# Vector engine placed under manual order in the batched two-layer graph-attention kernel, with the per-slot work re-sequenced to match

A Trainium2 kernel in Tile, reviewed for correctness before it was run.

## The reference

~~~python
import numpy as np
import jax
import jax.numpy as jnp
def _softmax(x, axis=-1):
    return jax.nn.softmax(x, axis=axis)
def _gelu(x):
    return jax.nn.gelu(x, approximate=True)
def _silu(x):
    return jax.nn.silu(x)
def _sigmoid(x):
    return jax.nn.sigmoid(x)
def _layernorm(x, axis=-1, eps=1e-5):
    m = jnp.mean(x, axis=axis, keepdims=True)
    v = jnp.var(x, axis=axis, keepdims=True)
    return (x - m) / jnp.sqrt(v + eps)
def _scatter_add(tgt, idx, src, axis=0):
    return tgt.at[idx].add(src)
def _segment_sum(src, seg, n):
    return jax.ops.segment_sum(src, seg, n)
kernel_name = 'mk_adj_seq_d2_adj_512_bb131c'
def setup_inputs(seed: int = 0):
    np.random.seed(seed)
    _w = jnp.asarray
    def _rec_inputs():
        import jax
        import jax.numpy as jnp
        _gk = jax.random.key(seed)
        x = -0.0002928 + 1 * jax.random.normal(jax.random.fold_in(_gk, 1), (32, 512, 512), jnp.float32)
        _a = jax.random.bernoulli(jax.random.fold_in(_gk, 2), 0.03125, (32, 512, 512))
        _a = jnp.logical_or(_a, jnp.swapaxes(_a, -1, -2))
        _a = jnp.logical_or(_a, jnp.eye(512, dtype=bool))
        _af = _a.astype(jnp.float32)
        _af = _af / jnp.maximum(_af.sum(-1, keepdims=True), 1.0)
        adj = _af
        return x, adj
    x, adj = _rec_inputs()
    def _L0_gnn_setup():
        import jax, jax.numpy as jnp
        import numpy as np
        B, N, D, H = (8, 1024, 512, 8)
        DK = D // H
        LN_EPS = 1e-05
        ADJ_MIN = 1e-08
        def _layer_norm(x, gamma, beta):
            mu = jnp.mean(x, axis=-1, keepdims=True)
            var = jnp.mean(jnp.square(x - mu), axis=-1, keepdims=True)
            return (x - mu) * jax.lax.rsqrt(var + LN_EPS) * gamma + beta
        key = jax.random.key(seed)
        ks = jax.random.split(key, 12)
        x = jax.random.normal(ks[0], (B, N, D), dtype=jnp.float32)
        adj = jax.random.uniform(ks[1], (B, N, N), dtype=jnp.float32)
        adj = adj / jnp.sum(adj, axis=-1, keepdims=True)
        s = 1.0 / np.sqrt(D)
        Wq = jax.random.normal(ks[2], (D, D), dtype=jnp.float32) * s
        bq = jnp.zeros((D,), dtype=jnp.float32)
        Wk = jax.random.normal(ks[3], (D, D), dtype=jnp.float32) * s
        bk = jnp.zeros((D,), dtype=jnp.float32)
        Wv = jax.random.normal(ks[4], (D, D), dtype=jnp.float32) * s
        bv = jnp.zeros((D,), dtype=jnp.float32)
        Wo = jax.random.normal(ks[5], (D, D), dtype=jnp.float32) * s
        bo = jnp.zeros((D,), dtype=jnp.float32)
        gamma = jnp.ones((D,), dtype=jnp.float32)
        beta = jnp.zeros((D,), dtype=jnp.float32)
        return {'x': x, 'adj': adj, 'Wq': Wq, 'bq': bq, 'Wk': Wk, 'bk': bk, 'Wv': Wv, 'bv': bv, 'Wo': Wo, 'bo': bo, 'gamma': gamma, 'beta': beta}
    _L0_gnn_all = _L0_gnn_setup()
    _L0_gnn_in = {k: v for k, v in _L0_gnn_all.items() if k in ('Wq', 'bq', 'Wk', 'bk', 'Wv', 'bv', 'Wo', 'bo', 'gamma', 'beta', )}
    del _L0_gnn_all
    def _L1_gnn_setup():
        import jax, jax.numpy as jnp
        import numpy as np
        BS, N, H = (8, 2048, 512)
        NEG_INF = -1000000000.0
        LEAKY_SLOPE = 0.01
        key = jax.random.key(seed)
        ks = jax.random.split(key, 8)
        feats = jax.random.normal(ks[0], (BS, N, H), dtype=jnp.float32)
        adj = jax.random.randint(ks[1], (BS, N, N), 0, 2).astype(jnp.float32)
        adj = jnp.maximum(adj, jnp.eye(N, dtype=jnp.float32)[None])
        s = 1.0 / np.sqrt(H)
        return {'feats': feats, 'adj_mat': adj, 'fc_w': jax.random.normal(ks[2], (H, H), dtype=jnp.float32) * s, 'fc_b': jax.random.normal(ks[3], (H,), dtype=jnp.float32) * s, 'q_w': jax.random.normal(ks[4], (1, H), dtype=jnp.float32) * s, 'q_b': jax.random.normal(ks[5], (1,), dtype=jnp.float32) * s, 'k_w': jax.random.normal(ks[6], (1, H), dtype=jnp.float32) * s, 'k_b': jax.random.normal(ks[7], (1,), dtype=jnp.float32) * s}
    _L1_gnn_all = _L1_gnn_setup()
    _L1_gnn_in = {k: v for k, v in _L1_gnn_all.items() if k in ('fc_w', 'fc_b', 'q_w', 'q_b', 'k_w', 'k_b', )}
    del _L1_gnn_all
    return {
        "x": x,
        "adj": adj,
        "L0_gnn_Wq": _L0_gnn_in["Wq"],
        "L0_gnn_bq": _L0_gnn_in["bq"],
        "L0_gnn_Wk": _L0_gnn_in["Wk"],
        "L0_gnn_bk": _L0_gnn_in["bk"],
        "L0_gnn_Wv": _L0_gnn_in["Wv"],
        "L0_gnn_bv": _L0_gnn_in["bv"],
        "L0_gnn_Wo": _L0_gnn_in["Wo"],
        "L0_gnn_bo": _L0_gnn_in["bo"],
        "L0_gnn_gamma": _L0_gnn_in["gamma"],
        "L0_gnn_beta": _L0_gnn_in["beta"],
        "L1_gnn_fc_w": _L1_gnn_in["fc_w"],
        "L1_gnn_fc_b": _L1_gnn_in["fc_b"],
        "L1_gnn_q_w": _L1_gnn_in["q_w"],
        "L1_gnn_q_b": _L1_gnn_in["q_b"],
        "L1_gnn_k_w": _L1_gnn_in["k_w"],
        "L1_gnn_k_b": _L1_gnn_in["k_b"],
    }
def reference(x, adj, L0_gnn_Wq, L0_gnn_bq, L0_gnn_Wk, L0_gnn_bk, L0_gnn_Wv, L0_gnn_bv, L0_gnn_Wo, L0_gnn_bo, L0_gnn_gamma, L0_gnn_beta, L1_gnn_fc_w, L1_gnn_fc_b, L1_gnn_q_w, L1_gnn_q_b, L1_gnn_k_w, L1_gnn_k_b):
    import jax
    import jax.numpy as jnp
    def _L0_gnn_ref(x, adj, Wq, bq, Wk, bk, Wv, bv, Wo, bo, gamma, beta):
        import jax, jax.numpy as jnp
        import numpy as np
        B, N, D, H = (8, 1024, 512, 8)
        DK = D // H
        LN_EPS = 1e-05
        ADJ_MIN = 1e-08
        def _layer_norm(x, gamma, beta):
            mu = jnp.mean(x, axis=-1, keepdims=True)
            var = jnp.mean(jnp.square(x - mu), axis=-1, keepdims=True)
            return (x - mu) * jax.lax.rsqrt(var + LN_EPS) * gamma + beta
        b, n, d = x.shape
        q = (x @ Wq.T + bq).reshape(b, n, H, DK).transpose(0, 2, 1, 3)
        k = (x @ Wk.T + bk).reshape(b, n, H, DK).transpose(0, 2, 1, 3)
        v = (x @ Wv.T + bv).reshape(b, n, H, DK).transpose(0, 2, 1, 3)
        logits = jnp.einsum('bhqd,bhkd->bhqk', q, k) / np.sqrt(DK)
        logits = logits + jnp.log(jnp.clip(adj, ADJ_MIN, None))[:, None, :, :]
        attn = jax.nn.softmax(logits, axis=-1)
        out = jnp.einsum('bhqk,bhkd->bhqd', attn, v)
        out = out.transpose(0, 2, 1, 3).reshape(b, n, d)
        out = out @ Wo.T + bo
        return _layer_norm(x + out, gamma, beta)
    def _L1_gnn_ref(feats, adj_mat, fc_w, fc_b, q_w, q_b, k_w, k_b):
        import jax, jax.numpy as jnp
        import numpy as np
        BS, N, H = (8, 2048, 512)
        NEG_INF = -1000000000.0
        LEAKY_SLOPE = 0.01
        feat_proj = jnp.einsum('bnh,oh->bno', feats, fc_w) + fc_b
        q = jnp.einsum('bnh,oh->bno', feat_proj, q_w) + q_b
        k = jnp.einsum('bnh,oh->bno', feat_proj, k_w) + k_b
        logits = q + jnp.swapaxes(k, 2, 1)
        masked = logits + (1.0 - adj_mat) * NEG_INF
        masked = jnp.where(masked >= 0, masked, LEAKY_SLOPE * masked)
        atten = jax.nn.softmax(masked, axis=-1)
        out = jnp.einsum('bnm,bmh->bnh', atten, feat_proj)
        return out + feats
    x = _L0_gnn_ref(x, adj, L0_gnn_Wq, L0_gnn_bq, L0_gnn_Wk, L0_gnn_bk, L0_gnn_Wv, L0_gnn_bv, L0_gnn_Wo, L0_gnn_bo, L0_gnn_gamma, L0_gnn_beta)
    x = _L1_gnn_ref(x, adj, L1_gnn_fc_w, L1_gnn_fc_b, L1_gnn_q_w, L1_gnn_q_b, L1_gnn_k_w, L1_gnn_k_b)
    return x
~~~

## The kernel before

This version passed the check below.

~~~python
from contextlib import ExitStack
import concourse.bass as bass
import concourse.tile as tile
from concourse import mybir
from concourse.bass import ts
from concourse.masks import make_identity
from concourse._compat import with_exitstack
FP = mybir.dt.float32
I32 = mybir.dt.int32
AF = mybir.ActivationFunctionType
ALU = mybir.AluOpType
AX = mybir.AxisListType
PE = mybir.EngineType.PE
P = 128
HEADS = 8
LN_EPS = 1e-5
ADJ_MIN = 1e-8
NEG_INF = -1e9
LEAKY_SLOPE = 0.01
SUM_MIN, SUM_MAX = 1e-17, 1e17
@with_exitstack
def kernel_body(
    ctx: ExitStack,
    tc: tile.TileContext,
    x: bass.AP,
    adj: bass.AP,
    wqT: bass.AP,
    wkT: bass.AP,
    wvT: bass.AP,
    woT: bass.AP,
    fcT: bass.AP,
    bq: bass.AP,
    bk: bass.AP,
    bv: bass.AP,
    bo: bass.AP,
    gamma: bass.AP,
    beta: bass.AP,
    fc_b: bass.AP,
    q_w: bass.AP,
    k_w: bass.AP,
    q_b: bass.AP,
    k_b: bass.AP,
    out: bass.AP,
):
    nc = tc.nc
    B, N, D = x.shape
    DK = D // HEADS
    NC = N // P
    DC = D // P
    NPAIR = HEADS // 2
    SCALE = 1.0 / (DK ** 0.5)
    assert 2 * DK == P and N == 512 and D == 512
    const = ctx.enter_context(tc.tile_pool(name="const", bufs=1))
    nc.scalar.preload_act_table_set("natural_log_exp_and_others")
    ident = const.tile([P, P], FP, name="ident")
    make_identity(nc, ident)
    ones = const.tile([P, P], FP, name="ones")
    nc.gpsimd.memset(ones, 1.0)
    eps = const.tile([P, 1], FP, name="eps")
    nc.gpsimd.memset(eps, LN_EPS)
    seen = const.tile([P, 2 * B + 1], FP, name="seen")
    def load_weight(w, name):
        w_sb = const.tile([P, DC, D], FP, name=name)
        nc.sync.dma_start(out=w_sb, in_=w.rearrange("(c p) o -> p c o", p=P))
        return w_sb
    def load_row(pool, v, name):
        v_sb = pool.tile([P, v.shape[0]], FP, name=name)
        nc.sync.dma_start(out=v_sb, in_=v.partition_broadcast(P))
        return v_sb
    def load_col(pool, v, name):
        v_sb = pool.tile([P, DC], FP, name=name)
        nc.sync.dma_start(out=v_sb, in_=v)
        return v_sb
    def load_b(dst, src):
        nc.sync.dma_start(out=dst, in_=src.rearrange("(c p) d -> p c d", p=P))
    BL = 32
    def load_blocks(dst, src):
        for j in range(P // BL):
            nc.sync.dma_start(
                out=dst[j * BL : (j + 1) * BL, :, :].rearrange("r t (m f) -> r t m f", f=BL),
                in_=src.rearrange("(m r) (t j f) -> j r t m f", r=BL, j=P // BL, f=BL)[j],
            )
    def spread_blocks(dst, src):
        for i in range(P // BL):
            for j in range(P // BL):
                nc.sync.dma_start(
                    out=dst[j * BL : (j + 1) * BL, i, :].rearrange("r (m f) -> r m f", f=BL),
                    in_=src[i * BL : (i + 1) * BL, :, :].rearrange(
                        "r c (t q f) -> q r (c t) f", q=P // BL, f=BL)[j],
                )
    K = {}
    def load_first_constants():
        K["wq"] = load_weight(wqT, "wq")
        K["bq"] = load_col(const, bq, "bq")
        nc.vector.tensor_scalar_mul(K["bq"], K["bq"], SCALE)
        K["wk"] = load_weight(wkT, "wk")
        K["bk"] = load_col(const, bk, "bk")
        K["wv"] = load_weight(wvT, "wv")
    def load_constants():
        K["wo"] = load_weight(woT, "wo")
        K["fc"] = load_weight(fcT, "fc")
        K["bo"] = load_row(const, bo, "bo")
        K["gamma"] = load_row(const, gamma, "gamma")
        K["cc"] = load_row(const, beta, "cc")
        K["q0"] = load_row(const, q_b, "q0")
        K["k0"] = load_row(const, k_b, "k0")
        for name in ("uq", "uk"):
            K[name] = const.tile([P, D], FP, name=name)
    def fold_units(psum, scratch):
        rows, more = scratch
        fcb, qw, kw, junk = (rows[:, i, :] for i in range(4))
        diag = [more[:, 0, :], more[:, 1, :]]
        bvc, gc, bc, part0, part1, col0, col1 = (
            more[:, 2, 4 * i : 4 * i + 4] for i in range(7)
        )
        extra = more[:, 2, 32:34]
        for row, vec in ((fcb, fc_b), (qw, q_w), (kw, k_w)):
            nc.sync.dma_start(out=row, in_=vec.partition_broadcast(P))
        with nc.allow_non_contiguous_dma("three vectors"):
            for col, vec in ((bvc, bv), (gc, gamma), (bc, beta)):
                nc.sync.dma_start(out=col, in_=vec.rearrange("(c p) -> p c", p=P))
        def row_times(col, w, name):
            ps = psum.tile([P, D], FP, tag="m", name=f"ps_{name}")
            for c in range(DC):
                nc.tensor.matmul(
                    ps, col[:, c : c + 1].to_broadcast([P, P]), w[:, c, :],
                    start=(c == 0), stop=(c == DC - 1),
                )
            return ps
        vectors = (
            (qw, col0, part0, diag[0], "uq", K["q0"]),
            (kw, col1, part1, diag[1], "uk", K["k0"]),
        )
        def bias():
            nc.vector.tensor_add(K["bo"], K["bo"], row_times(bvc, K["wo"], "bvwo"))
            for w, col, _, _, _, _ in vectors:
                for c in range(DC):
                    nc.vector.scalar_tensor_tensor(
                        junk, K["fc"][:, c, :], 1.0, w, ALU.mult, ALU.mult,
                        accum_out=col[:, c : c + 1],
                    )
        def offset():
            nc.vector.tensor_add(K["cc"], K["cc"], row_times(bc, K["fc"], "bfc"))
            nc.vector.tensor_add(K["cc"], K["cc"], fcb)
            for w, col, part, dg, _, b0 in vectors:
                nc.vector.tensor_mul(part, col, bc)
                nc.vector.scalar_tensor_tensor(
                    junk, fcb, 1.0, w, ALU.mult, ALU.mult, accum_out=extra[:, 1:2]
                )
                nc.vector.tensor_add(b0, b0, extra[:, 1:2])
                nc.vector.tensor_mul(col, col, gc)
                for c in range(DC):
                    nc.vector.tensor_scalar_mul(dg[:, ts(c, P)], ident, col[:, c : c + 1])
            for c in range(DC):
                nc.vector.tensor_scalar_mul(
                    K["fc"][:, c, :], K["fc"][:, c, :], gc[:, c : c + 1]
                )
        def spread():
            for _, _, part, dg, name, b0 in vectors:
                ps = psum.tile([P, D], FP, tag="m", name=f"ps_{name}")
                nc.tensor.matmul(ps, ones, dg, start=True, stop=True)
                nc.vector.tensor_copy(K[name], ps)
                ps = psum.tile([P, D], FP, tag="m", name=f"ps_{name}_part")
                nc.tensor.matmul(ps[:, :DC], ones, part, start=True, stop=True)
                nc.vector.tensor_reduce(extra[:, 0:1], ps[:, :DC], AX.X, ALU.add)
                nc.vector.tensor_add(b0, b0, extra[:, 0:1])
        return [bias, offset, spread]
    def transpose_units(src, dst, psum, evict, name):
        units = []
        for i in range(4):
            def unit(i=i):
                pt = psum.tile([P, 512], FP, tag="m", name=f"pt_{name}_{i}")
                for c in range(4):
                    nc.tensor.transpose(pt[:, ts(c, P)], src[:, c, ts(i, P)], ident)
                evict(dst[:, i, :], pt)
            units.append(unit)
        return units
    def product(ps, lhs, rhs):
        for i in range(4):
            nc.tensor.matmul(ps, lhs(i), rhs(i), start=(i == 0), stop=(i == 3))
    def v_units(s, psum, name):
        def unit(c):
            pv = psum.tile([P, D], FP, tag="m", name=f"pv_{name}_{c}")
            product(pv, lambda i: s["xT"][:, i, ts(c, P)], lambda i: K["wv"][:, i, :])
            nc.scalar.copy(s["v"][:, c, :], pv)
        return [lambda c=c: unit(c) for c in range(NC)]
    def qk_units(s, p, qT, kT, psum, name):
        def unit(w, b, to, scale, what):
            ps = psum.tile([P, N], FP, tag="m", name=f"p{what}_{name}_{p}")
            product(ps, lambda i: w[:, i, ts(p, P)], lambda i: s["xT"][:, i, :])
            nc.scalar.activation(to, ps, AF.Identity, bias=b[:, p : p + 1], scale=scale)
        return [
            lambda: unit(K["wq"], K["bq"], qT, SCALE, "q"),
            lambda: unit(K["wk"], K["bk"], kT, 1.0, "k"),
        ]
    def wo_units(s, psum, small, name):
        s["mv"] = small.tile([P, NC, 2], FP, tag="mv", name=f"mv_{name}")
        def unit(c):
            n = s["n"][:, c, :]
            pw = psum.tile([P, D], FP, tag="m", name=f"pw_{name}_{c}")
            product(pw, lambda i: s["oT"][i][:, ts(c, P)], lambda i: K["wo"][:, i, :])
            nc.vector.tensor_add(n, pw, n)
            st = small.tile([P, 6], FP, tag="st", name=f"st_{name}_{c}")
            nc.vector.bn_stats(st, n)
            nc.vector.bn_aggr(s["mv"][:, c, :], st)
        return [lambda c=c: unit(c) for c in range(NC)]
    def normalise(s, small, work, name):
        mean, var = s["mv"][:, :, 0], s["mv"][:, :, 1]
        rstd = small.tile([P, NC], FP, tag="rstd", name=f"rstd_{name}")
        t = small.tile([P, NC], FP, tag="rt", name=f"rt_{name}")
        nc.scalar.activation(rstd, var, AF.Ln, bias=eps)
        nc.scalar.activation(rstd, rstd, AF.Exp, scale=-0.5)
        nc.vector.tensor_mul(t, rstd, rstd)
        nc.vector.scalar_tensor_tensor(t, var, LN_EPS, t, ALU.add, ALU.mult)
        nc.vector.tensor_scalar(t, t, -0.5, 1.5, ALU.mult, ALU.add)
        nc.vector.tensor_mul(rstd, rstd, t)
        s["q"] = small.tile([P, NC], FP, tag="q", name=f"q_{name}")
        s["k"] = small.tile([P, NC], FP, tag="k", name=f"k_{name}")
        for c in range(NC):
            n = s["n"][:, c, :]
            nc.vector.tensor_scalar(
                n, n, mean[:, c : c + 1], rstd[:, c : c + 1], ALU.subtract, ALU.mult
            )
            for u, to in ((K["uk"], s["k"]), (K["uq"], s["q"])):
                junk = work.tile([P, D], FP, tag="junk", name=f"junk_{name}_{c}")
                nc.vector.scalar_tensor_tensor(
                    junk, n, 1.0, u, ALU.mult, ALU.mult, accum_out=to[:, c : c + 1]
                )
        nc.vector.tensor_scalar_add(s["k"], s["k"], K["k0"])
        nc.vector.tensor_scalar_add(s["q"], s["q"], K["q0"])
    def spread_k(s, work, dram, name):
        d = dram.tile([NC, P], FP, tag="dk", name=f"dk_{name}")
        with nc.allow_non_contiguous_dma("one column per tile of rows"):
            nc.sync.dma_start(out=d.rearrange("c p -> p c"), in_=s["k"])
        s["kb"] = work.tile([P, NC, P], FP, tag="kb", name=f"kb_{name}")
        nc.sync.dma_start(
            out=s["kb"], in_=d.unsqueeze(0).to_broadcast([P, NC, P])
        )
    def weigh(s, small, name):
        kb = s["kb"].rearrange("p c m -> p (c m)")
        e = s["e"]
        nc.vector.tensor_scalar(e, e, 1.0, -NEG_INF, ALU.subtract, ALU.mult)
        s["r"] = small.tile([P, NC], FP, tag="r", name=f"r_{name}")
        for c in range(NC):
            ec = e[:, c, :]
            nc.vector.scalar_tensor_tensor(ec, kb, s["q"][:, c : c + 1], ec, ALU.add, ALU.add)
            nc.vector.scalar_tensor_tensor(ec, ec, LEAKY_SLOPE, ec, ALU.mult, ALU.max)
            nm = small.tile([P, 1], FP, tag="nm", name=f"nm_{name}_{c}")
            nc.vector.tensor_reduce(nm, ec, AX.X, ALU.max, negate=True)
            nc.scalar.activation(ec, ec, AF.Exp, bias=nm, accum_out=s["r"][:, c : c + 1])
        nc.vector.reciprocal(s["r"], s["r"])
    def residual(s):
        def over(row):
            return row.unsqueeze(1).to_broadcast([P, NC, D])
        nc.vector.tensor_mul(s["yb"], s["n"], over(K["gamma"]))
        nc.vector.tensor_add(s["yb"], s["yb"], over(K["cc"]))
    def z_units(s, psum, name):
        def unit(d):
            pz = psum.tile([P, N], FP, tag="m", name=f"pz_{name}_{d}")
            product(pz, lambda i: s["n"][:, i, ts(d, P)], lambda i: s["eT"][:, i, :])
            nc.scalar.copy(s["zT"][:, d, :], pz)
        return [lambda d=d: unit(d) for d in range(DC)]
    def out_units(s, dst, psum, work, name):
        def unit(c):
            pg = psum.tile([P, D], FP, tag="m", name=f"pg_{name}_{c}")
            product(pg, lambda i: s["zT"][:, i, ts(c, P)], lambda i: K["fc"][:, i, :])
            o = work.tile([P, D], FP, tag="o", name=f"o_{name}_{c}", bufs=2)
            nc.scalar.activation(o, pg, AF.Copy, scale=s["r"][:, c : c + 1])
            nc.vector.tensor_add(o, o, s["yb"][:, c, :])
            nc.sync.dma_start(out=dst[ts(c, P), :], in_=o)
        return [lambda c=c: unit(c) for c in range(NC)]
    def fast(ctx):
        io = ctx.enter_context(tc.tile_pool(name="io", bufs=1))
        act = ctx.enter_context(tc.tile_pool(name="act", bufs=1))
        small = ctx.enter_context(tc.tile_pool(name="small", bufs=4))
        ps_s = ctx.enter_context(tc.tile_pool(name="ps_s", bufs=2, space=bass.MemoryType.PSUM))
        ps_o = ctx.enter_context(tc.tile_pool(name="ps_o", bufs=1, space=bass.MemoryType.PSUM))
        ps_m = ctx.enter_context(tc.tile_pool(name="ps_m", bufs=3, space=bass.MemoryType.PSUM))
        dram = ctx.enter_context(tc.tile_pool(name="dram", bufs=2, space=bass.MemoryType.DRAM))
        S = [dict() for _ in range(B)]
        def load_x(b):
            s = S[b]
            if b == 0:
                s["n"] = act.tile([P, NC, D], FP, tag="n", name=f"n_{b}")
                load_b(s["n"], x[b])
            else:
                s["x"] = io.tile([P, DC, N], FP, tag="x", name=f"x_{b}")
                load_blocks(s["x"], x[b])
        def load_a(b):
            s = S[b]
            s["a"] = io.tile([P, NC, N], FP, tag="a", name=f"a_{b}")
            load_blocks(s["a"], adj[b])
        def load_again(b):
            s = S[b]
            if b == B - 1:
                s["n"] = io.tile([P, NC, D], FP, tag="x", name=f"n_{b}")
            elif b > 0:
                s["n"] = act.tile([P, NC, D], FP, tag="n", name=f"n_{b}")
            if b > 0:
                load_b(s["n"], x[b])
            if b < B - 1:
                s["e"] = act.tile([P, NC, N], FP, tag="L1", name=f"e_{b}", bufs=2)
                load_b(s["e"], adj[b])
            for c in range(NC):
                nc.gpsimd.tensor_add(s["n"][:, c, :], s["n"][:, c, :], K["bo"])
        def load_last_e():
            s = S[B - 1]
            s["e"] = io.tile([P, NC, N], FP, tag="a", name=f"e_{B - 1}")
            load_b(s["e"], adj[B - 1])
        def transposes(dst, src):
            return [
                lambda c=c: nc.vector.transpose(dst[:, c, :], src[:, c, :]) for c in range(4)
            ]
        def xT(b):
            s = S[b]
            s["xT"] = act.tile([P, DC, N], FP, tag="xT", name=f"xT_{b}")
            if b == 0:
                return transpose_units(s["n"], s["xT"], ps_m, nc.scalar.copy, f"x_{b}")
            return transposes(s["xT"], s["x"])
        def cT(b):
            s = S[b]
            s["cT"] = act.tile([P, NC, N], FP, tag="cT", name=f"cT_{b}", bufs=2)
            return transposes(s["cT"], s["a"])
        def v(b):
            s = S[b]
            s["v"] = act.tile([P, NC, D], FP, tag="v", name=f"v_{b}", bufs=2)
            return v_units(s, ps_m, b)
        def qk(b, p):
            s = S[b]
            s["qT", p] = act.tile([P, N], FP, tag="qT", name=f"qT_{b}_{p}", bufs=2)
            s["kT", p] = act.tile([P, N], FP, tag="kT", name=f"kT_{b}_{p}", bufs=2)
            return qk_units(s, p, s["qT", p], s["kT", p], ps_m, b)
        def score(b, p, kc):
            s = S[b]
            sc = ps_s.tile([P, 2, N], FP, tag="s", name=f"sc_{b}_{p}_{kc}")
            for j in range(2):
                rows = slice(j * DK, (j + 1) * DK)
                nc.tensor.matmul(
                    sc[:, j, :], s["kT", p][rows, ts(kc, P)], s["qT", p][rows, :],
                    start=True, stop=True,
                )
            at = act.tile([P, 2, N], FP, tag="at", name=f"at_{b}_{p}_{kc}", bufs=6)
            nc.scalar.activation(at, sc, AF.Exp)
            nc.vector.scalar_tensor_tensor(
                at, s["cT"][:, kc, :].unsqueeze(1).to_broadcast([P, 2, N]), ADJ_MIN, at,
                ALU.max, ALU.mult,
            )
            s["at", p, kc] = at
        def first_sum(b, p):
            s = S[b]
            s["as", p] = act.tile([P, 2, N], FP, tag="as", name=f"as_{b}_{p}", bufs=2)
            nc.vector.tensor_add(s["as", p], s["at", p, 0], s["at", p, 1])
        def last_sums(b, p):
            s = S[b]
            for kc in range(2, NC):
                nc.vector.tensor_add(s["as", p], s["as", p], s["at", p, kc])
        def values(b, p):
            s = S[b]
            s.setdefault("oT", [None] * NPAIR)
            def part(half):
                if half == 0:
                    s["po", p] = ps_o.tile([P, N], FP, tag="po", name=f"po_{b}_{p}")
                for kc in (2 * half, 2 * half + 1):
                    for j in range(2):
                        h = 2 * p + j
                        nc.tensor.matmul(
                            s["po", p][j * DK : (j + 1) * DK, :],
                            s["v"][:, kc, h * DK : (h + 1) * DK],
                            s["at", p, kc][:, j, :],
                            start=(kc == 0), stop=(kc == NC - 1),
                        )
                if half == 1:
                    s["oT"][p] = act.tile([P, N], FP, tag="oT", name=f"oT_{b}_{p}", bufs=6)
                    nc.scalar.copy(s["oT"][p], s["po", p])
            return [lambda: part(0), lambda: part(1)]
        def divide(b, p):
            s = S[b]
            ps = ps_m.tile([P, N], FP, tag="m", name=f"ps_{b}_{p}")
            for h in range(4):
                nc.tensor.matmul(
                    ps[h * BL : (h + 1) * BL, :], ones[:, :BL], s["as", p + h // 2][:, h % 2, :],
                    start=True, stop=True,
                )
            r = act.tile([P, N], FP, tag="r", name=f"r_{b}_{p}", bufs=1)
            nc.scalar.copy(r, ps)
            m = 4 * N // P
            d0 = dram.tile([4, N], FP, tag="d0", name=f"d0_{b}_{p}")
            nc.sync.dma_start(out=d0, in_=r.rearrange("(h r) n -> h r n", r=BL)[:, 0, :])
            c = small.tile([P, 2, m], FP, tag="c", name=f"c_{b}_{p}")
            nc.sync.dma_start(out=c[:, 0, :], in_=d0.rearrange("h (a m) -> (h a) m", m=m))
            i = 2 * b + p // 2
            nc.vector.tensor_scalar(c[:, 1, :], c[:, 0, :], SUM_MAX, None, ALU.is_le)
            nc.vector.scalar_tensor_tensor(
                c[:, 1, :], c[:, 0, :], SUM_MIN, c[:, 1, :], ALU.is_ge, ALU.mult,
                accum_out=seen[:, i : i + 1],
            )
            nc.vector.reciprocal(c[:, 0, :], c[:, 0, :])
            d1 = dram.tile([P, m], FP, tag="d1", name=f"d1_{b}_{p}")
            nc.sync.dma_start(out=d1, in_=c[:, 0, :])
            s["R", p] = act.tile([P, 2, N], FP, tag="R", name=f"R_{b}_{p}")
            d1 = d1.rearrange("(k j a) m -> j k (a m)", k=2, j=2)
            for j in range(2):
                nc.sync.dma_start(
                    out=s["R", p][j * DK : (j + 1) * DK, :, :],
                    in_=d1[j].unsqueeze(0).to_broadcast([DK, 2, N]),
                )
        def scale(b, p):
            s = S[b]
            for k in range(2):
                oT = s["oT"][p + k]
                nc.vector.tensor_mul(oT, oT, s["R", p][:, k, :])
        def divide_here(b, p):
            s = S[b]
            ps = ps_m.tile([P, N], FP, tag="m", name=f"ps_{b}_{p}")
            for j in range(2):
                nc.tensor.matmul(
                    ps[j * DK : (j + 1) * DK, :], ones[:, :DK], s["as", p][:, j, :],
                    start=True, stop=True,
                )
            i = 2 * B - 1 + p % 2
            r = act.tile([P, N], FP, tag="r", name=f"rs_{b}_{p}", bufs=1)
            R = act.tile([P, 2, N], FP, tag="R", name=f"t_{b}_{p}")
            t, junk = R[:, 0, :], R[:, 1, :]
            nc.scalar.activation(r, ps, AF.Ln)
            nc.scalar.activation(r, r, AF.Exp, scale=-1.0)
            nc.vector.tensor_mul(t, ps, r)
            nc.vector.scalar_tensor_tensor(
                junk, ps, SUM_MAX, t, ALU.is_le, ALU.mult, accum_out=seen[:, i : i + 1]
            )
            nc.vector.scalar_tensor_tensor(t, t, 2.0, r, ALU.subtract, ALU.mult)
            oT = s["oT"][p]
            nc.vector.scalar_tensor_tensor(oT, oT, -1.0, t, ALU.mult, ALU.mult)
        def z(b):
            s = S[b]
            s["zT"] = act.tile([P, DC, N], FP, tag="L1", name=f"zT_{b}", bufs=2)
            return z_units(s, ps_m, b)
        def eT(b):
            s = S[b]
            s["eT"] = act.tile([P, NC, N], FP, tag="L1", name=f"eT_{b}", bufs=2)
            if b == B - 1:
                return transpose_units(s["e"], s["eT"], ps_m, nc.scalar.copy, f"e_{b}")
            eP = s["eP"].rearrange("p q (c t f) -> p t c q f", c=NC, f=BL)
            return [lambda t=t: nc.vector.transpose(
                s["eT"][:, t, :].rearrange("p (c q f) -> p c q f", c=NC, f=BL), eP[:, t]
            ) for t in range(NC)]
        def find_range():
            low = const.tile([P, 2], FP, name="low")
            g = seen[:, : 2 * B - 1]
            nc.vector.tensor_scalar(g, g, 4 * N // P - 0.5, None, ALU.is_ge)
            nc.vector.tensor_reduce(low[:, 0:1], g, AX.X, ALU.min)
            t = seen[:, 2 * B - 1 :]
            nc.vector.tensor_scalar_add(t, t, -float(N))
            nc.vector.tensor_mul(t, t, t)
            nc.vector.tensor_scalar(t, t, 0.25, None, ALU.is_le)
            nc.vector.tensor_reduce(low[:, 1:2], t, AX.X, ALU.min)
            pf = ps_m.tile([P, 512], FP, tag="m", name="pf")
            nc.tensor.transpose(pf[:2, :P], low, ident)
            least = const.tile([2, 1], FP, name="least")
            nc.vector.tensor_reduce(least, pf[:2, :P], AX.X, ALU.min)
            one = ps_m.tile([P, 512], FP, tag="m", name="one")
            nc.tensor.transpose(one[:1, :2], least, ident[:2, :2])
            bad = const.tile([1, 1], FP, name="bad")
            nc.vector.tensor_reduce(bad, one[:1, :2], AX.X, ALU.min)
            flag = const.tile([1, 1], I32, name="flag")
            nc.vector.tensor_scalar(flag, bad, -1.0, 1.0, ALU.mult, ALU.add)
            return flag
        def slot(b, p):
            nonlocal rest
            last, nxt = b - 1, b + 1
            def between(long, short):
                n, m, units = len(long), len(short), []
                for i, u in enumerate(long):
                    units.append(u)
                    units += short[i * m // n : (i + 1) * m // n]
                return units
            behind = None
            if p == 0:
                one = []
                if last >= 0:
                    one = values(last, 3) + [lambda: divide(last, 2)]
                    behind = lambda: scale(last, 2)
                two = qk(b, 1)
                three = []
                if b >= 2:
                    two = between(two, eT(b - 2))
                    three = z(b - 2)
            if p == 1:
                one = values(b, 0)
                two = qk(b, 2)
                three = wo_units(S[last], ps_m, small, last) if last >= 0 else [bias]
            if p == 2:
                if last >= 0:
                    normalise(S[last], small, act, last)
                    spread_k(S[last], act, dram, last)
                one = values(b, 1) + [lambda: divide(b, 0)]
                behind = lambda: scale(b, 0)
                two = qk(b, 3)
                three = []
                if b >= 2:
                    three = out_units(S[b - 2], out[b - 2], ps_m, act, b - 2)
                if nxt < B:
                    three = between(three, xT(nxt)) if three else xT(nxt)
                if b == 0:
                    three = [offset] + three
                if b == B - 1 and b >= 2:
                    three, rest = three[:2], three[2:]
            if p == 3:
                one = values(b, 2)
                if b == B - 1:
                    one = one + [lambda: divide_here(b, 2)]
                two = qk(nxt, 0) if nxt < B else []
                if last >= 0:
                    two = two[:1] + [lambda: layer1(last)] + two[1:]
                if b == 0:
                    two = two + [spread]
                if b == B - 1 and b >= 2:
                    two = rest + two
                if nxt < B:
                    two = between(two, cT(nxt))
                three = v(nxt) if nxt < B else []
            for kc in (0, 1):
                score(b, p, kc)
            for u in one:
                u()
            for kc in (2, 3):
                score(b, p, kc)
            for u in two[:1]:
                u()
            first_sum(b, p)
            for u in two[1:]:
                u()
            if behind:
                behind()
            for u in three:
                u()
            last_sums(b, p)
        def layer1(b):
            s = S[b]
            weigh(s, small, b)
            if b < B - 1:
                s["eP"] = io.tile([P, NC, N], FP, tag="a", name=f"eP_{b}")
                spread_blocks(s["eP"], s["e"])
            s["yb"] = act.tile([P, NC, D], FP, tag="yb", name=f"yb_{b}")
            residual(s)
        load_x(0)
        load_first_constants()
        load_a(0)
        load_constants()
        for u in xT(0) + qk(0, 0) + v(0) + cT(0):
            u()
        bias, offset, spread = fold_units(
            ps_m,
            (
                act.tile([P, 4, 512], FP, tag="L1", name="fold_rows", bufs=2),
                act.tile([P, 4, 512], FP, tag="yb", name="fold_more"),
            ),
        )
        rest = []
        for b in range(B):
            for p in range(NPAIR):
                if p == 0 and b + 1 < B:
                    load_x(b + 1)
                if p == 1 and b + 1 < B:
                    load_a(b + 1)
                if p == 1 and b >= 1:
                    load_again(b - 1)
                slot(b, p)
        last = B - 1
        load_again(last)
        for u in values(last, 3) + [lambda: divide_here(last, 3)]:
            u()
        for u in wo_units(S[last], ps_m, small, last):
            u()
        normalise(S[last], small, act, last)
        spread_k(S[last], act, dram, last)
        if last >= 1:
            for u in eT(last - 1) + [load_last_e] + z(last - 1):
                u()
        layer1(last)
        if last >= 1:
            for u in out_units(S[last - 1], out[last - 1], ps_m, act, last - 1):
                u()
        for u in eT(last):
            u()
        flag = find_range()
        for u in z(last) + out_units(S[last], out[last], ps_m, act, last):
            u()
        return flag
    def general(ctx, b):
        act = ctx.enter_context(tc.tile_pool(name="g_act", bufs=1))
        small = ctx.enter_context(tc.tile_pool(name="g_small", bufs=2))
        ps_s = ctx.enter_context(tc.tile_pool(name="g_ps_s", bufs=1, space=bass.MemoryType.PSUM))
        ps_m = ctx.enter_context(tc.tile_pool(name="g_ps_m", bufs=2, space=bass.MemoryType.PSUM))
        dram = ctx.enter_context(tc.tile_pool(name="g_dram", bufs=1, space=bass.MemoryType.DRAM))
        def tile3(name):
            return act.tile([P, 4, 512], FP, name=f"g_{name}")
        def of(t):
            return t[bass.ds(b, 1)].rearrange("o n d -> (o n) d")
        s = {k: tile3(k) for k in ("n", "a", "e", "xT", "v", "yb", "eT", "zT")}
        load_b(s["n"], of(x))
        load_b(s["a"], of(adj))
        load_b(s["e"], of(adj))
        units = transpose_units(s["n"], s["xT"], ps_m, nc.scalar.copy, "gx")
        units += v_units(s, ps_m, "g")
        for u in units:
            u()
        for c in range(NC):
            nc.gpsimd.tensor_add(s["n"][:, c, :], s["n"][:, c, :], K["bo"])
        s["oT"] = []
        for p in range(NPAIR):
            qT = act.tile([P, N], FP, tag="qT", name=f"g_qT_{p}")
            kT = act.tile([P, N], FP, tag="kT", name=f"g_kT_{p}")
            for u in qk_units(s, p, qT, kT, ps_m, "g"):
                u()
            att = act.tile([P, 2, NC, N], FP, tag="att", name=f"g_att_{p}")
            for c in range(NC):
                sc = ps_s.tile([P, 2, N], FP, tag="s", name=f"g_sc_{p}_{c}")
                for j in range(2):
                    rows = slice(j * DK, (j + 1) * DK)
                    nc.tensor.matmul(
                        sc[:, j, :], qT[rows, ts(c, P)], kT[rows, :], start=True, stop=True
                    )
                nmax = small.tile([P, 2], FP, tag="nmax", name=f"g_nmax_{p}_{c}")
                nc.vector.tensor_reduce(nmax, sc, AX.X, ALU.max, negate=True)
                rsum = small.tile([P, 2], FP, tag="rsum", name=f"g_rsum_{p}_{c}")
                for j in range(2):
                    at = att[:, j, c, :]
                    nc.scalar.activation(at, sc[:, j, :], AF.Exp, bias=nmax[:, j : j + 1])
                    nc.vector.scalar_tensor_tensor(
                        at, s["a"][:, c, :], ADJ_MIN, at, ALU.max, ALU.mult,
                        accum_out=rsum[:, j : j + 1],
                    )
                nc.vector.reciprocal(rsum, rsum)
                for j in range(2):
                    at = att[:, j, c, :]
                    nc.vector.tensor_scalar_mul(at, at, rsum[:, j : j + 1])
            po = ps_m.tile([P, N], FP, tag="po", name=f"g_po_{p}", bufs=1)
            for j in range(2):
                for kc in range(NC):
                    pt = ps_m.tile([P, N], FP, tag="m", name=f"g_pa_{p}_{j}_{kc}")
                    for c in range(NC):
                        nc.tensor.transpose(pt[:, ts(c, P)], att[:, j, c, ts(kc, P)], ident)
                    atT = act.tile([P, N], FP, tag="atT", name=f"g_atT_{p}_{j}_{kc}", bufs=2)
                    nc.scalar.copy(atT, pt)
                    h = 2 * p + j
                    nc.tensor.matmul(
                        po[j * DK : (j + 1) * DK, :], s["v"][:, kc, h * DK : (h + 1) * DK], atT,
                        start=(kc == 0), stop=(kc == NC - 1),
                    )
            oT = act.tile([P, N], FP, tag="oT", name=f"g_oT_{p}", bufs=NPAIR)
            nc.vector.tensor_copy(oT, po)
            s["oT"].append(oT)
        for u in wo_units(s, ps_m, small, "g"):
            u()
        normalise(s, small, act, "g")
        spread_k(s, act, dram, "g")
        weigh(s, small, "g")
        residual(s)
        units = transpose_units(s["e"], s["eT"], ps_m, nc.scalar.copy, "ge")
        units += z_units(s, ps_m, "g") + out_units(s, of(out), ps_m, act, "g")
        for u in units:
            u()
    with ExitStack() as inner, tc.manual_schedule(engines={PE}):
        flag = fast(inner)
    again = nc.values_load(flag[0:1, 0:1], min_val=0, max_val=1,
                           skip_runtime_bounds_check_because="it is 0 or 1 by its making")
    with tc.If(again > 0):
        with tc.For_i(0, B, 1) as b, ExitStack() as inner:
            general(inner, b)
def kernel(**inputs):
    import numpy as _np
    import concourse.bacc as _bacc
    import concourse.tile as _tile
    from concourse import mybir as _mybir
    from concourse.bass_utils import run_bass_kernel_spmd as _run
    g = {name: _np.asarray(a) for name, a in inputs.items()}
    d = g["x"].shape[-1]
    laid = {
        "x": g["x"],
        "adj": g["adj"],
        "wqT": g["L0_gnn_Wq"].T,
        "wkT": g["L0_gnn_Wk"].T,
        "wvT": g["L0_gnn_Wv"].T,
        "woT": g["L0_gnn_Wo"].T,
        "fcT": g["L1_gnn_fc_w"].T,
        "bq": g["L0_gnn_bq"].reshape(d // P, P).T,
        "bk": g["L0_gnn_bk"].reshape(d // P, P).T,
        "bv": g["L0_gnn_bv"],
        "bo": g["L0_gnn_bo"],
        "gamma": g["L0_gnn_gamma"],
        "beta": g["L0_gnn_beta"],
        "fc_b": g["L1_gnn_fc_b"],
        "q_w": g["L1_gnn_q_w"].reshape(d),
        "k_w": g["L1_gnn_k_w"].reshape(d),
        "q_b": g["L1_gnn_q_b"],
        "k_b": g["L1_gnn_k_b"],
    }
    nc = _bacc.Bacc("TRN2", target_bir_lowering=False, num_devices=1)
    arrays, args = {}, []
    for name, a in laid.items():
        a = _np.ascontiguousarray(a)
        arrays[f"in_{name}_dram"] = a
        args.append(nc.dram_tensor(f"in_{name}_dram", a.shape, _mybir.dt.from_np(a.dtype), kind="ExternalInput").ap())
    args.append(nc.dram_tensor("out_0_dram", g["x"].shape, FP, kind="ExternalOutput").ap())
    with _tile.TileContext(nc) as tc:
        kernel_body(tc, *args)
    r = _run(nc, [arrays], core_ids=[0])
    return r.results[0]["out_0_dram"]
~~~

## The change

The main path now fixes the Vector engine's instruction order as well as the TensorEngine's, by `tc.manual_schedule(engines={PE, DVE})`. To make code order a good execution order, larger helpers are split: `score` from `factors`, `divide` from `divided`, `normalise` from `dots`, `mask` and `invert` out of `weigh`, and `layer1` into `softmax` and `rest_of_layer1`. `slot` is rewritten as one explicit sequence, so that Vector work waiting on DMA round trips or on ScalarE sits well after its producer. The arithmetic is meant to stay the same.

~~~diff
--- before.py
+++ after.py
@@ -10,8 +10,9 @@
 AF = mybir.ActivationFunctionType
 ALU = mybir.AluOpType
 AX = mybir.AxisListType
 PE = mybir.EngineType.PE
+DVE = mybir.EngineType.DVE
 P = 128
 HEADS = 8
 LN_EPS = 1e-5
 ADJ_MIN = 1e-8
@@ -48,9 +49,9 @@
     NC = N // P
     DC = D // P
     NPAIR = HEADS // 2
     SCALE = 1.0 / (DK ** 0.5)
-    assert 2 * DK == P and N == 512 and D == 512
+    assert 2 * DK == P and N == 512 and D == 512 and B >= 2
     const = ctx.enter_context(tc.tile_pool(name="const", bufs=1))
     nc.scalar.preload_act_table_set("natural_log_exp_and_others")
     ident = const.tile([P, P], FP, name="ident")
     make_identity(nc, ident)
@@ -213,15 +214,18 @@
         nc.vector.tensor_mul(t, rstd, rstd)
         nc.vector.scalar_tensor_tensor(t, var, LN_EPS, t, ALU.add, ALU.mult)
         nc.vector.tensor_scalar(t, t, -0.5, 1.5, ALU.mult, ALU.add)
         nc.vector.tensor_mul(rstd, rstd, t)
-        s["q"] = small.tile([P, NC], FP, tag="q", name=f"q_{name}")
-        s["k"] = small.tile([P, NC], FP, tag="k", name=f"k_{name}")
         for c in range(NC):
             n = s["n"][:, c, :]
             nc.vector.tensor_scalar(
                 n, n, mean[:, c : c + 1], rstd[:, c : c + 1], ALU.subtract, ALU.mult
             )
+    def dots(s, small, work, name):
+        s["q"] = small.tile([P, NC], FP, tag="q", name=f"q_{name}")
+        s["k"] = small.tile([P, NC], FP, tag="k", name=f"k_{name}")
+        for c in range(NC):
+            n = s["n"][:, c, :]
             for u, to in ((K["uk"], s["k"]), (K["uq"], s["q"])):
                 junk = work.tile([P, D], FP, tag="junk", name=f"junk_{name}_{c}")
                 nc.vector.scalar_tensor_tensor(
                     junk, n, 1.0, u, ALU.mult, ALU.mult, accum_out=to[:, c : c + 1]
@@ -235,20 +239,23 @@
         s["kb"] = work.tile([P, NC, P], FP, tag="kb", name=f"kb_{name}")
         nc.sync.dma_start(
             out=s["kb"], in_=d.unsqueeze(0).to_broadcast([P, NC, P])
         )
+    def mask(s):
+        e = s["e"]
+        nc.vector.tensor_scalar(e, e, 1.0, -NEG_INF, ALU.subtract, ALU.mult)
     def weigh(s, small, name):
         kb = s["kb"].rearrange("p c m -> p (c m)")
         e = s["e"]
-        nc.vector.tensor_scalar(e, e, 1.0, -NEG_INF, ALU.subtract, ALU.mult)
         s["r"] = small.tile([P, NC], FP, tag="r", name=f"r_{name}")
         for c in range(NC):
             ec = e[:, c, :]
             nc.vector.scalar_tensor_tensor(ec, kb, s["q"][:, c : c + 1], ec, ALU.add, ALU.add)
             nc.vector.scalar_tensor_tensor(ec, ec, LEAKY_SLOPE, ec, ALU.mult, ALU.max)
             nm = small.tile([P, 1], FP, tag="nm", name=f"nm_{name}_{c}")
             nc.vector.tensor_reduce(nm, ec, AX.X, ALU.max, negate=True)
             nc.scalar.activation(ec, ec, AF.Exp, bias=nm, accum_out=s["r"][:, c : c + 1])
+    def invert(s):
         nc.vector.reciprocal(s["r"], s["r"])
     def residual(s):
         def over(row):
             return row.unsqueeze(1).to_broadcast([P, NC, D])
@@ -340,21 +347,24 @@
                     start=True, stop=True,
                 )
             at = act.tile([P, 2, N], FP, tag="at", name=f"at_{b}_{p}_{kc}", bufs=6)
             nc.scalar.activation(at, sc, AF.Exp)
-            nc.vector.scalar_tensor_tensor(
-                at, s["cT"][:, kc, :].unsqueeze(1).to_broadcast([P, 2, N]), ADJ_MIN, at,
-                ALU.max, ALU.mult,
-            )
             s["at", p, kc] = at
-        def first_sum(b, p):
-            s = S[b]
-            s["as", p] = act.tile([P, 2, N], FP, tag="as", name=f"as_{b}_{p}", bufs=2)
-            nc.vector.tensor_add(s["as", p], s["at", p, 0], s["at", p, 1])
-        def last_sums(b, p):
-            s = S[b]
-            for kc in range(2, NC):
-                nc.vector.tensor_add(s["as", p], s["as", p], s["at", p, kc])
+        def factors(b, p, half):
+            s = S[b]
+            kcs = (2 * half, 2 * half + 1)
+            for kc in kcs:
+                at = s["at", p, kc]
+                nc.vector.scalar_tensor_tensor(
+                    at, s["cT"][:, kc, :].unsqueeze(1).to_broadcast([P, 2, N]), ADJ_MIN, at,
+                    ALU.max, ALU.mult,
+                )
+            if half == 0:
+                s["as", p] = act.tile([P, 2, N], FP, tag="as", name=f"as_{b}_{p}", bufs=2)
+                nc.vector.tensor_add(s["as", p], s["at", p, 0], s["at", p, 1])
+            else:
+                for kc in kcs:
+                    nc.vector.tensor_add(s["as", p], s["as", p], s["at", p, kc])
         def values(b, p):
             s = S[b]
             s.setdefault("oT", [None] * NPAIR)
             def part(half):
@@ -387,8 +397,13 @@
             d0 = dram.tile([4, N], FP, tag="d0", name=f"d0_{b}_{p}")
             nc.sync.dma_start(out=d0, in_=r.rearrange("(h r) n -> h r n", r=BL)[:, 0, :])
             c = small.tile([P, 2, m], FP, tag="c", name=f"c_{b}_{p}")
             nc.sync.dma_start(out=c[:, 0, :], in_=d0.rearrange("h (a m) -> (h a) m", m=m))
+            s["c", p] = c
+        def divided(b, p):
+            s = S[b]
+            c = s["c", p]
+            m = 4 * N // P
             i = 2 * b + p // 2
             nc.vector.tensor_scalar(c[:, 1, :], c[:, 0, :], SUM_MAX, None, ALU.is_le)
             nc.vector.scalar_tensor_tensor(
                 c[:, 1, :], c[:, 0, :], SUM_MIN, c[:, 1, :], ALU.is_ge, ALU.mult,
@@ -463,92 +478,92 @@
             nc.vector.tensor_reduce(bad, one[:1, :2], AX.X, ALU.min)
             flag = const.tile([1, 1], I32, name="flag")
             nc.vector.tensor_scalar(flag, bad, -1.0, 1.0, ALU.mult, ALU.add)
             return flag
-        def slot(b, p):
-            nonlocal rest
-            last, nxt = b - 1, b + 1
-            def between(long, short):
-                n, m, units = len(long), len(short), []
-                for i, u in enumerate(long):
-                    units.append(u)
-                    units += short[i * m // n : (i + 1) * m // n]
-                return units
-            behind = None
-            if p == 0:
-                one = []
-                if last >= 0:
-                    one = values(last, 3) + [lambda: divide(last, 2)]
-                    behind = lambda: scale(last, 2)
-                two = qk(b, 1)
-                three = []
-                if b >= 2:
-                    two = between(two, eT(b - 2))
-                    three = z(b - 2)
-            if p == 1:
-                one = values(b, 0)
-                two = qk(b, 2)
-                three = wo_units(S[last], ps_m, small, last) if last >= 0 else [bias]
-            if p == 2:
-                if last >= 0:
-                    normalise(S[last], small, act, last)
-                    spread_k(S[last], act, dram, last)
-                one = values(b, 1) + [lambda: divide(b, 0)]
-                behind = lambda: scale(b, 0)
-                two = qk(b, 3)
-                three = []
-                if b >= 2:
-                    three = out_units(S[b - 2], out[b - 2], ps_m, act, b - 2)
-                if nxt < B:
-                    three = between(three, xT(nxt)) if three else xT(nxt)
-                if b == 0:
-                    three = [offset] + three
-                if b == B - 1 and b >= 2:
-                    three, rest = three[:2], three[2:]
-            if p == 3:
-                one = values(b, 2)
-                if b == B - 1:
-                    one = one + [lambda: divide_here(b, 2)]
-                two = qk(nxt, 0) if nxt < B else []
-                if last >= 0:
-                    two = two[:1] + [lambda: layer1(last)] + two[1:]
-                if b == 0:
-                    two = two + [spread]
-                if b == B - 1 and b >= 2:
-                    two = rest + two
-                if nxt < B:
-                    two = between(two, cT(nxt))
-                three = v(nxt) if nxt < B else []
-            for kc in (0, 1):
-                score(b, p, kc)
-            for u in one:
-                u()
-            for kc in (2, 3):
-                score(b, p, kc)
-            for u in two[:1]:
-                u()
-            first_sum(b, p)
-            for u in two[1:]:
-                u()
-            if behind:
-                behind()
-            for u in three:
-                u()
-            last_sums(b, p)
-        def layer1(b):
+        def softmax(b):
             s = S[b]
             weigh(s, small, b)
             if b < B - 1:
                 s["eP"] = io.tile([P, NC, N], FP, tag="a", name=f"eP_{b}")
                 spread_blocks(s["eP"], s["e"])
+        def rest_of_layer1(b):
+            s = S[b]
             s["yb"] = act.tile([P, NC, D], FP, tag="yb", name=f"yb_{b}")
             residual(s)
+            invert(s)
+        def run(units):
+            for u in units:
+                u()
+        def slot(b, p):
+            nonlocal rest
+            last, nxt = b - 1, b + 1
+            for kc in (0, 1):
+                score(b, p, kc)
+            if p == 0 and last >= 0:
+                run(values(last, 3))
+                divide(last, 2)
+            if p > 0:
+                run(values(b, p - 1))
+            if p == 2:
+                divide(b, 0)
+            factors(b, p, 0)
+            if p == 2 and last >= 0:
+                normalise(S[last], small, act, last)
+            if p == 3:
+                scale(b, 0)
+                if b == B - 1:
+                    divide_here(b, 2)
+            for kc in (2, 3):
+                score(b, p, kc)
+            factors(b, p, 1)
+            if p < 3:
+                run(qk(b, p + 1))
+            elif nxt < B:
+                run(qk(nxt, 0))
+            if p == 0:
+                if last >= 0:
+                    divided(last, 2)
+                if b >= 2:
+                    run(eT(b - 2))
+                if nxt < B:
+                    load_a(nxt)
+                if b >= 2:
+                    run(z(b - 2))
+                if last >= 0:
+                    scale(last, 2)
+            if p == 1:
+                if nxt < B:
+                    run(cT(nxt))
+                if last >= 0:
+                    mask(S[last])
+                run(wo_units(S[last], ps_m, small, last) if last >= 0 else [bias])
+            if p == 2:
+                divided(b, 0)
+                if last >= 0:
+                    dots(S[last], small, act, last)
+                    spread_k(S[last], act, dram, last)
+                if nxt < B:
+                    run(xT(nxt))
+                units = [offset] if b == 0 else []
+                if b >= 2:
+                    units = out_units(S[b - 2], out[b - 2], ps_m, act, b - 2)
+                if b == B - 1:
+                    units, rest = units[:2], units[2:]
+                run(units)
+            if p == 3:
+                run(rest)
+                if last >= 0:
+                    softmax(last)
+                    rest_of_layer1(last)
+                if b == 0:
+                    spread()
+                if nxt < B:
+                    run(v(nxt))
         load_x(0)
         load_first_constants()
         load_a(0)
         load_constants()
-        for u in xT(0) + qk(0, 0) + v(0) + cT(0):
-            u()
+        run(xT(0) + qk(0, 0) + v(0) + cT(0))
         bias, offset, spread = fold_units(
             ps_m,
             (
                 act.tile([P, 4, 512], FP, tag="L1", name="fold_rows", bufs=2),
@@ -559,33 +574,29 @@
         for b in range(B):
             for p in range(NPAIR):
                 if p == 0 and b + 1 < B:
                     load_x(b + 1)
-                if p == 1 and b + 1 < B:
-                    load_a(b + 1)
                 if p == 1 and b >= 1:
                     load_again(b - 1)
                 slot(b, p)
         last = B - 1
         load_again(last)
-        for u in values(last, 3) + [lambda: divide_here(last, 3)]:
-            u()
-        for u in wo_units(S[last], ps_m, small, last):
-            u()
+        run(values(last, 3))
+        divide_here(last, 3)
+        run(wo_units(S[last], ps_m, small, last))
         normalise(S[last], small, act, last)
+        dots(S[last], small, act, last)
         spread_k(S[last], act, dram, last)
-        if last >= 1:
-            for u in eT(last - 1) + [load_last_e] + z(last - 1):
-                u()
-        layer1(last)
-        if last >= 1:
-            for u in out_units(S[last - 1], out[last - 1], ps_m, act, last - 1):
-                u()
-        for u in eT(last):
-            u()
+        run(eT(last - 1))
+        load_last_e()
+        run(z(last - 1))
+        mask(S[last])
+        softmax(last)
+        run(out_units(S[last - 1], out[last - 1], ps_m, act, last - 1))
+        rest_of_layer1(last)
+        run(eT(last))
         flag = find_range()
-        for u in z(last) + out_units(S[last], out[last], ps_m, act, last):
-            u()
+        run(z(last) + out_units(S[last], out[last], ps_m, act, last))
         return flag
     def general(ctx, b):
         act = ctx.enter_context(tc.tile_pool(name="g_act", bufs=1))
         small = ctx.enter_context(tc.tile_pool(name="g_small", bufs=2))
@@ -652,16 +663,19 @@
             s["oT"].append(oT)
         for u in wo_units(s, ps_m, small, "g"):
             u()
         normalise(s, small, act, "g")
+        dots(s, small, act, "g")
         spread_k(s, act, dram, "g")
+        mask(s)
         weigh(s, small, "g")
+        invert(s)
         residual(s)
         units = transpose_units(s["e"], s["eT"], ps_m, nc.scalar.copy, "ge")
         units += z_units(s, ps_m, "g") + out_units(s, of(out), ps_m, act, "g")
         for u in units:
             u()
-    with ExitStack() as inner, tc.manual_schedule(engines={PE}):
+    with ExitStack() as inner, tc.manual_schedule(engines={PE, DVE}):
         flag = fast(inner)
     again = nc.values_load(flag[0:1, 0:1], min_val=0, max_val=1,
                            skip_runtime_bounds_check_because="it is 0 or 1 by its making")
     with tc.If(again > 0):
~~~

## The check

The check is the build for the chip, then a run in the instruction-level simulator with its race detector on. The run must end, and the outputs must be finite and agree with the reference within bounds. The ways it can end:

A. it passes
B. a data race: two accesses to the same memory (SBUF, PSUM or DRAM) that nothing orders, a PSUM bank conflict among them
C. a semaphore race: a wait that different increments can meet, or an increment or clear that is not ordered with a wait and can change what the wait sees
D. deadlock or hang: instructions wait on each other for ever, whether the build finds the cycle, the simulator stops, or the run times out
E. NaN or inf turns up in an output or on the way
F. wrong values: finite, but they differ from the reference by more than the check allows
G. a read of memory that was never written or still holds another tile's data, or an access out of bounds
H. the build refuses the kernel: no space, an operand or instruction that the hardware rules do not allow, or a check of the builder such as low-precision accumulation
I. the chip stops the program with an error

## The review, before the run

The main new risk is a slot cycle. With PE and DVE both fixed, it is enough that every first write finds its slot freed by code that stands earlier. B = 32; (b,p) names a slot.

**`L1`, two slots.** The write order is fold_rows, e_0, eT_0, zT_0, e_1, eT_1, zT_1 and so on.
- eT_{b-2} at (b,0) needs zT_{b-3}, last read by `out_units` at (b-1,2), or fold_rows, last used in `offset` at (0,2).
- zT_{b-2} needs e_{b-2}, last read by `spread_blocks` at (b-1,3).
- e_{b-1}, from `load_again` before (b,1), needs eT_{b-2}, last read by `z` at (b,0).
- In the tail, zT_29 is freed by `run(rest)` at (31,3), so eT_30 fits. zT_30 takes e_30's slot. eT_31 and zT_31 follow `z(30)` and `out_units(30)`.

**`a` in io, one slot.** The order is a_{b+1}, eP_{b-1}, a_{b+2}. `load_a(nxt)` now stands after `run(eT(b - 2))`, which frees eP_{b-2}. `run(cT(nxt))` at (b,1) frees it before `softmax(last)` writes eP at (b,3). e_31 follows `run(eT(last - 1))`.

**`xT`, one slot.** DVE writes xT_{b+1} at (b,2) after `run(qk(b, p + 1))` has emitted qk(b,3), the last reader of xT_b. v(b) ran at (b-1,3).

**`at`, six slots.** Four from the previous pair plus two new ones make six. Tiles 2 and 3 are written only after `run(values(b, p - 1))`, or `values(last, 3)` at p = 0. Each `values` follows both `factors` halves of its pair.

**`as`, two slots.** `divide(b, 0)` and `divide(last, 2)` stand before `factors(b, p, 0)`, which starts the third tile. `divide_here(31, 2)` follows the second half of pair 2.

**`R`, one slot.** R_{b,0} is filled from `divided` at (b,2) and consumed by `scale(b, 0)` at (b,3). R_{b,2} is filled and consumed at (b+1,0). At b = 31, `scale(b, 0)` precedes `divide_here(b, 2)`, which reuses the tag.

**Others.**
- `oT`: at most five of six live.
- `cT`: cT_{b-1} is dead before cT_{b+1}.
- `v`: v_{b-1} is last read at (b,0).
- `yb`: fold_more ends in `spread` at (0,3), yb_0 starts at (1,3), and yb_31 follows `out_units(30)`.
- `n` and `x`: n_{b-1} follows z(b-2). n_31 follows xT(31).

Code order is therefore a valid order for every tag. Each tag is first written in code order, so the earliest unissued instruction can always proceed. Reordering on ACT, Pool and the DMA queues cannot close a cycle.

**PSUM.** `s` takes 2×2 banks, `po` 1 and `m` 3, which makes 8 as before. Each `m` tile is evacuated by code just after its matmuls, with no later PE dependency.

**Data order of the split helpers.** `mask` runs after e is loaded and before `weigh` on every path: (b,1), the tail and `general`. `invert` precedes every `out_units` that reads `s["r"]`: r_30 at (31,3), r_31 in the tail. `dots` first runs at (1,2), after `spread` at (0,3). `bias` (0,1) precedes `offset` (0,2), so fc is still unscaled for the dot products. bo is complete before `load_again(0)`.

**Uninitialised reads.** `seen` has 65 columns. `divided` fills 0 to 62 and `divide_here` fills 63 and 64, all before `find_range`.

**Closures.** `rest` stays bound in `fast`, is empty until (31,2), and is run once at (31,3). `divided` defines its own `c`, `m` and `i`.

**Races.** All buffers remain Tile tiles, DRAM scratch included, so semaphores are still generated. No hand-written semaphore exists.

**Numerics.** The sum order at0+at1+at2+at3 and every formula are unchanged.

**Least trust.** The `L1` and `a` rings across (b,3) to (b+1,1) and the tail. DVE blocks at its head there, and one misplaced line would deadlock the build. The order above closes. What remains is how the builder treats DVE in `manual_schedule`.

A 0.86, B 0.02, C 0.01, D 0.05, E 0.01, F 0.015, G 0.01, H 0.02, I 0.005.

Forecast: A.

## The result

The version passed the check. It also gave the right result on a Trainium2 chip.

## An earlier try

An earlier version of this change deadlocked:

~~~text
DeadlockException: Deadlock detected!
Tile t_31_2_15480 (needed by I-15483, InstTensorTensor from kernel.py::441) is waiting for a slot of tag 'R' of pool 'act' (bufs=1); all of that tag's slots are held by R_31_0_15410.
If the tiles on a line above must be live at the same time, raise bufs= for their tag or give some of them another tag.
  line 715, in kernel: with _tile.TileContext(nc) as tc:
~~~

From that version to this one:

~~~diff
--- before.py
+++ after.py
@@ -485,6 +485,8 @@
             if b < B - 1:
                 s["eP"] = io.tile([P, NC, N], FP, tag="a", name=f"eP_{b}")
                 spread_blocks(s["eP"], s["e"])
+        def rest_of_layer1(b):
+            s = S[b]
             s["yb"] = act.tile([P, NC, D], FP, tag="yb", name=f"yb_{b}")
             residual(s)
             invert(s)
@@ -503,13 +505,13 @@
                 run(values(b, p - 1))
             if p == 2:
                 divide(b, 0)
-            if p == 3 and b == B - 1:
-                divide_here(b, 2)
             factors(b, p, 0)
             if p == 2 and last >= 0:
                 normalise(S[last], small, act, last)
             if p == 3:
                 scale(b, 0)
+                if b == B - 1:
+                    divide_here(b, 2)
             for kc in (2, 3):
                 score(b, p, kc)
             factors(b, p, 1)
@@ -551,6 +553,7 @@
                 run(rest)
                 if last >= 0:
                     softmax(last)
+                    rest_of_layer1(last)
                 if b == 0:
                     spread()
                 if nxt < B:
@@ -589,6 +592,7 @@
         mask(S[last])
         softmax(last)
         run(out_units(S[last - 1], out[last - 1], ps_m, act, last - 1))
+        rest_of_layer1(last)
         run(eT(last))
         flag = find_range()
         run(z(last) + out_units(S[last], out[last], ps_m, act, last))
~~~

## Why

**The place a run decides: the single slot of `R`.** The tag has `bufs=1`. `R_31_0` is filled by DMAs from `divided(b, 0)` in slot (31,2) and last read by `scale(b, 0)` in slot (31,3). `divide_here(b, 2)` takes a new tile of the same tag in slot (31,3), named `t_31_2`, and first writes it with `nc.vector.tensor_mul(t, ps, r)`.

In the earlier try, slot (31,3) called `divide_here(b, 2)` before `factors(b, p, 0)` and `scale(b, 0)` after it. The waiter's first write therefore stood ahead of the holder's last read, and both are Vector instructions. With DVE under `tc.manual_schedule(engines={PE, DVE})`, the multiply waited for a slot that only later instructions of the same queue could free. The message shows the wait: `t_31_2_15480` is waiting for a slot of tag 'R', and "all of that tag's slots are held by R_31_0_15410"; the order of the two instructions is read from the code. The new version puts `divide_here(b, 2)` straight after `scale(b, 0)`, and the build passes.

**The second moved line: the single slot of `yb`.** The earlier try wrote `yb` inside `softmax`. In the tail, `softmax(last)` stands before `out_units(S[last - 1], ...)`, whose `nc.vector.tensor_add(o, o, s["yb"][:, c, :])` is the last read of yb_30. By the same argument, the residual multiply for yb_31 would have waited on a later Vector instruction. The message names only `R`, so this second cycle is read from the code (not run on its own). `rest_of_layer1(last)` now follows those `out_units`.

The version before the change had the same tail order, `layer1(last)` and then `out_units` of the previous batch, and it passed. There only PE was fixed, so Vector work that was ready could go ahead of the waiting write.

**The other rings, counted in code order.**
- `L1` has two slots. For b >= 3, eT_{b-2} at (b,0) takes the slot of zT_{b-3}, whose last reader is `out_units` at (b-1,2); eT_0 takes that of fold_rows, last used in `offset` at (0,2). zT_{b-2} takes the slot of e_{b-2}, read last by `spread_blocks` at (b-1,3). e_{b-1} follows `run(z(b - 2))`. In the tail, `run(rest)` at (31,3) has released zT_29 before eT_30 is written.
- `a` has one slot. `run(eT(b - 2))` reads eP_{b-2} before `load_a(nxt)`, and `run(cT(nxt))` reads a_{b+1} before `softmax(last)` writes eP_{b-1}.
- `as` has two slots. `divide(b, 0)` and `divide(last, 2)` precede the `factors(b, p, 0)` that writes the third tile.
- `at` has six slots. Four tiles of the previous pair plus two new ones fill them, and the `values` call before tiles 2 and 3 releases four.

**Numbers.** `factors` multiplies each `at` tile before `values` reads it, and it sums tiles 0 to 3 in the old order. `mask` precedes `weigh`, and `invert` precedes every `out_units` that reads `s["r"]`. `divided` fills columns 0 to 62 of `seen`, and `divide_here` fills 63 and 64. Tile still draws the semaphores from the tiles' accesses, whichever order is fixed.

**What is not settled.** Nothing shown tells whether the branch `tc.If(again > 0)` was taken, so the new calls in `general` may have been built without being executed. The earlier try with DVE left free, and the new version with only one of the two moves, are not run. No timing is shown.

## On a chip

The chip evaluates ScalarE's Exp and Ln as table-driven cubics that are not fp32-exact (the Trainium skill, "ScalarE: Activation LUTs"). The run on a Trainium2 chip gave the right result with them for the inputs used. Whether `general` ran there is not shown.

## The review in hindsight

The forecast was right, and the deciding step was the slot count per tag in code order. Two of its lines name exactly the places where the earlier try differs: "At b = 31, `scale(b, 0)` precedes `divide_here(b, 2)`, which reuses the tag" and "yb_31 follows `out_units(30)`". It also said, of the `L1` and `a` rings, that one misplaced line would deadlock the build; the earlier try shows such a deadlock on `R`.

Its least trust went to the `L1` and `a` rings, which hold as it counted them. The deadlock shown for the earlier try was on the one-slot tag `R`, where a special case for the last batch adds a user that the other trips do not have. The condition `if b == B - 1` inside slot 3 marks that place before any run.

A small gap is `general`: the review names that path only for `mask`, and did not say that a passing run need not execute it.

## What to carry to other kernels

When an engine is put under manual order, recount every tag whose tiles that engine writes or reads: check that the last access to the old tile stands in code before the first write of the new one, since otherwise the engine may wait on its own later instruction. That an order passed while the engine was free does not show that it holds once fixed, since ready work could then overtake a waiting write. Start with the one-slot tags, and with first-trip, last-trip and tail branches that add a second kind of user to a tag.
